# A change to a kernel

A Trainium2 kernel in raw Bass. Each change is traced through the code before it is run; then its result is given, and at the end why.

## The inputs

From the reference program:

~~~python
kernel_name = 'mk_decoder_postln_d1_seqx_r8_7bde76'
~~~

The reference program's inputs, by name, type and shape:

~~~text
x: float32 [8, 128, 512]
ctx_1024: float32 [8, 128, 128]
mask_SxS2_ff0: float32 [128, 128]
L0_attn_in_proj_w: float32 [18560, 512]
L0_attn_conv_w: float32 [10240, 1, 4]
L0_attn_conv_b: float32 [10240]
L0_attn_dt_bias: float32 [128]
L0_attn_A_log: float32 [128]
L0_attn_D: float32 [128]
L0_attn_norm_w: float32 [8192]
L0_attn_out_proj_w: float32 [512, 8192]
L0_ffn_W_gate: float16 [1792, 512]
L0_ffn_W_up: float16 [1792, 512]
L0_ffn_W_down: float16 [512, 1792]
~~~

## The kernel

This version passes the check below. Parts that the changes do not touch are left out, as marked.

~~~python
from contextlib import ExitStack
import numpy as np
import concourse.bass as bass
from concourse import mybir
F32 = mybir.dt.float32
F32R = mybir.dt.float32r
F16 = mybir.dt.float16
BF16 = mybir.dt.bfloat16
ALU = mybir.AluOpType
ACT = mybir.ActivationFunctionType
AX = mybir.AxisListType
P = 128
BATCH = 8
SEQ = 128
HID = 512
TOK = BATCH * SEQ
KD = HID // P
HALF = 512
HB = HALF // SEQ
HEADS = 128
HD = 64
GROUPS = 8
TILES = HEADS * HD // P
TPG = TILES // GROUPS
TPH = 4
TAPS = 4
EPS = 1e-5
NEVER = -3.0e38
GATE0, HS0, B0, C0, DT0 = 0, TILES, 2 * TILES, 2 * TILES + GROUPS, 2 * TILES + 2 * GROUPS
PER = TPG + 1
STEPS = GROUPS * PER
def holds_bc(s):
    return s % PER == 0
def tile_at(s):
    return s - s // PER - 1
def conv_at(s):
    return 2 * s + 2 * ((s + PER - 1) // PER)
KV = 8
REP = 4
AD = 16
FF = 1792
# ... lines 42 to 47 stand in the diff
    cum_dram = nc.dram_tensor("cum_scratch", [HEADS + 2, 2, HALF], F32).ap()
    ctx = ExitStack()
    with ctx:
        def sem(name):
            return ctx.enter_context(nc.semaphore(name))
        def sb(name, shape, dt, stack=ctx):
            return stack.enter_context(nc.sbuf_tensor(name, shape, dt))
        def bank(name):
            return ctx.enter_context(nc.psum_tensor(name, [P, HALF], F32))
        ps_hs = [bank("ps_hs0"), bank("ps_hs1")]
        ps_gate = [bank("ps_gate0"), bank("ps_gate1")]
        ps_tr = ps_gate[1]
        ps_dec = [bank("ps_dec0"), bank("ps_dec1")]
        ps_y = [bank("ps_y0"), bank("ps_y1")]
        acc = sb("acc", [P, BATCH, HID], F32)
# ... lines 63 to 69 left out
        g_acc = sb2("g_acc", [P, BATCH, HID], F32)
# ... lines 71 to 79 left out
        conv = [sb2(f"conv{i}", [P, HB, SEQ], F32) for i in range(2)]
        hs = [sb2(f"hs{i}", [P, BATCH, SEQ], F32) for i in range(2)]
        sg = [sb2(f"sg{i}", [P, BATCH, SEQ], F32) for i in range(2)]
        xdt = sb2("xdt", [P, BATCH, P], F32)
        m_sb = sb2("m_sb", [P, 4, HB, SEQ], F32)
        cum_bc = [sb2(f"cum_bc{i}", [P, 2, HALF], F32) for i in range(2)]
        neg_cum = sb2("neg_cum", [P, BATCH, HEADS], F32)
        cb = sb2("cb", [P, BATCH, SEQ], F32)
        sq_acc = sb2("sq_acc", [P, TOK], F32)
        sq_tmp = sb2("sq_tmp", [P, 2, HALF], F32)
        dt_tok = sb2("dt_tok", [P, BATCH, HEADS], F32)
        cw = sb2("cw", [P, TILES + 2 * GROUPS, TAPS], F32)
        cbias = sb2("cbias", [P, TILES + 2 * GROUPS], F32)
# ... lines 93 to 96 left out
        rstd_g = sb2("rstd_g", [P, BATCH], F32)
        s2.close()
        s3 = ExitStack()
        def sb3(name, shape, dt):
            return sb(name, shape, dt, s3)
        k_rep = sb3("k_rep", [P, BATCH, KD, SEQ], F32)
        v_raw = sb3("v_raw", [P, BATCH, P], F32)
        v_ext = sb3("v_ext", [P, BATCH, KV, VW], F32)
        mask_sb = sb3("mask_sb", [P, SEQ], F32)
        kbd_mask = sb3("kbd_mask", [P, 2, REP], F32)
        k_bd0 = sb3("k_bd0", [P, REP, SEQ], F32)
        sb3("fill_x", [P, 376], F32)
        h_hi = sb3("h_hi", [P, MT, HALF], F32R)
        wd_sb = sb3("wd_sb", [P, MT, HID], F32R)
        sil = sb3("sil", [P, 2, HALF], F32)
        y_out = sb3("y_out", [P, 2, HID], F32)
        h_f = sb3("h_f", [P, 2, HALF], F32)
        wd_raw = sb3("wd_raw", [P, 2, HID], F16)
        sb3("fill_wo", [P, 512], F32)
        q_t = [sb3(f"q_t{i}", [P, KD, SEQ], F32) for i in range(2)]
        k_bd = [k_bd0, sb3("k_bd1", [P, REP, SEQ], F32)]
# ... lines 118 to 130 stand in the diff
        x2_lo = sb3("x2_lo", [P, KD, TOK], F16)
        s3.close()
        s4 = ExitStack()
        h_lo = sb("h_lo", [P, MT, HALF], F32R, s4)
        s4.close()
        S = {n: sem(n) for n in (
            "passed", "id_zero", "ident_ok", "ones_ok", "par_in", "x_in", "xt_in0", "xt_in1",
            "xt_in2", "xt_in3", "x_hi_ok", "x_lo_ok",
# ... lines 139 to 143 left out
            "y_ps", "t_ok", "g_ok", "g_hi_ok", "g_lo_ok", "sq_ok", "sq_add", "wo_in0", "wo_in1", "wo_sc_ok", "wo_hi_ok", "wo_lo_ok",
            "o_ps", "gacc_ok", "ss_ps", "rstd_v", "rstd_root", "rstd_inv", "acc_ok",
            "k_in", "v_in", "m3_in", "m3_neg", "v_zero", "v_ones", "v_ok", "kbd_m", "kbd_ok",
            "st1", "mv1", "var1", "root1", "inv1", "x1_ok", "q_ps", "q_sb",
            "s_ps", "s_max", "p_exp", "pt_ps", "pt_a", "pt_v", "pv_ps", "pvs_ok", "back_ps", "rec_ok", "att_ok",
            "xa_ok", "st2", "mv2", "var2", "root2", "inv2", "x2_ok", "x2_tr", "x2_hi_ok", "x2_lo_ok",
# ... lines 150 to 158 left out
        def need(eng, semaphore, value):
            if value > 0:
                eng.wait_ge(semaphore, value)
# ... lines 162 to 168 left out
        x_raw = g_acc[:, :, :].rearrange("p (k h) s -> p k (h s)", k=KD)
# ... lines 170 to 183 left out
        S_PS = (ps_hs, ps_dec)
        PV_PS = ps_y[0]
        BACK_PS = ps_y[1]
        block = ctx.enter_context(nc.Block())
        @block.sync
        def _(sp):
# ... lines 190 to 215 left out
            sp.dma_start(acc[:, :, :], x_nat.rearrange("(b p) d -> p b d", p=P)).then_inc(S["x_in"], 16)
# ... lines 217 to 244 left out
            sp.dma_start(mask_sb[:, :], attn_mask).then_inc(S["m3_in"], 16)
# ... lines 246 to 259 left out
        def _(pool):
# ... lines 261 to 277 left out
            def keep_causal(t, bh):
                wait_alone(pool, BC_IN[bh], 16 * t + 16)
                part = cum_bc[bh][:, :, :].rearrange("p e (b s) -> p (e b) s", s=SEQ)
                gp.affine_select(out=part, in_=part, compare_op=ALU.is_ge, fill=NEVER, base=0,
                                 pattern=[[0, 2 * HB], [1, SEQ]], channel_multiplier=-1).then_inc(S["bc_ok"], 1)
            def add_square(t, bh):
                wait_alone(pool, S["sq_ok"], 2 * t + bh + 1)
                part = sq_acc[:, bh * HALF:(bh + 1) * HALF]
                if t % TPG == 0:
                    if t:
                        wait_alone(pool, S["ss_ps"], t // TPG)
                    gp.tensor_copy(part, sq_tmp[:, bh, :]).then_inc(S["sq_add"], 1)
                else:
                    pool.wait_ge(S["sq_add"], 2 * t + bh - 1)
                    gp.tensor_tensor(part, part, sq_tmp[:, bh, :], ALU.add).then_inc(S["sq_add"], 1)
# ... lines 293 to 299 left out
            for s in range(STEPS):
# ... lines 301 to 311 left out
                if j == 0 and t:
                    wait_alone(pool, S["o_ps"], BATCH * (t // TPH))
# ... lines 314 to 322 left out
            gp.memset(v_ext[:, :, :, :], 0.0).then_inc(S["v_zero"], 1)
# ... lines 324 to 331 left out
            gp.tensor_tensor(kbd_mask[:, 0, :], kbd_mask[:, 0, :], kbd_mask[:, 1, :], ALU.add).then_inc(S["kbd_m"], 1)
            pool.wait_ge(S["v_zero"], 1)
            gp.memset(v_ext[:, :, :, AD:AD + 1], 1.0).then_inc(S["v_ones"], 1)
# ... lines 335 to 339 left out
            pool.wait_ge(S["k_in"], 16 * 2 * REP)
            for i in range(CHUNKS):
                need(pool, S["s_ps"], 2 * i - 2)
                gp.tensor_tensor(k_bd[i % 2][:, :, :],
                                 k_rep[:, i // KD, i % KD, :].unsqueeze(1).broadcast_to([P, REP, SEQ]),
                                 kbd_mask[:, 0, :].unsqueeze(2).broadcast_to([P, REP, SEQ]),
                                 ALU.mult).then_inc(S["kbd_ok"], 1)
            pool.wait_ge(S["acc_ok"], BATCH * GROUPS)
            pool.wait_ge(S["o_ps"], 2 * BATCH * GROUPS)
# ... lines 349 to 352 left out
        def _(act):
            sc = nc.scalar
            for k in range(KD):
                act.wait_ge(XT_IN[k], 16)
                sc.activation(x_hi[:, k, :], x_raw[:, k, :], ACT.Copy).then_inc(S["x_hi_ok"], 1)
                if k == 0:
                    act.wait_ge(S["wdt_in"], 16)
                    sc.activation(w_hi[1][:, 0], w_raw[1][:, 0], ACT.Copy).then_inc(S["wdt_hi"], 1)
# ... lines 361 to 366 left out
            sc.activation(a_col[:, :], a_col[:, :], ACT.Exp).then_inc(S["a_exp"], 1)
            act.wait_ge(S["dt_dve"], 1)
            sc.activation(dt_u, dt_u, ACT.Exp, scale=-1.0).then_inc(S["dt_act"], 1)
            act.wait_ge(S["dt_dve"], 2)
            sc.activation(dt_l, dt_w, ACT.Ln).then_inc(S["dt_act"], 1)
# ... lines 372 to 375 left out
            def first_tap(s, sub, h):
# ... lines 377 to 383 left out
                sc.activation(flat(conv[h][:, :, :]), (ps_hs, ps_gate)[sub][h][:, :], ACT.Identity,
                              bias=cbias[:, at:at + 1], scale=cw[:, at, TAPS - 1:TAPS]).then_inc(S["c_ok"], 1)
# ... lines 386 to 392 left out
            def silu(s, sub, h):
# ... lines 394 to 396 left out
                sc.activation(half((hs, sg)[sub][s % 2], h), conv[h][:, :, :], ACT.Silu).then_inc(S["silu_ok"], 1)
            def gate(s, h):
                slot_free(s, h)
                act.wait_ge(S["gate_ps"], 2 * s + h + 1)
                sc.activation(flat(half(sg[s % 2], h)), ps_gate[h][:, :], ACT.Silu).then_inc(S["sg_ok"], 1)
            def decay(t, q):
# ... lines 403 to 409 left out
                for b in range(HB):
                    cols = slice(b * SEQ, (b + 1) * SEQ)
                    x = sc.activation(ps_dec[e][:, cols], cum_bc[bh][:, e, cols], ACT.Exp,
                                      bias=neg_cum[:, bh * HB + b, head:head + 1])
                x.then_inc(S["exp_ok"], 1)
            def squares(t, bh):
# ... lines 416 to 419 left out
                sc.activation(sq_tmp[:, bh, :], ps_y[bh][:, :], ACT.Square).then_inc(S["sq_ok"], 1)
            def root_group(g):
                act.wait_ge(S["rstd_v"], g + 1)
                sc.activation(rstd_g[:, :], rstd_g[:, :], ACT.Sqrt).then_inc(S["rstd_root"], 1)
# ... lines 424 to 428 left out
            for s in range(STEPS):
                more = s + 1 < STEPS
# ... lines 431 to 445 left out
                if more:
# ... lines 447 to 449 left out
                if more:
# ... lines 451 to 457 left out
                need(act, S["wo_lo_ok"], t - 1)
                sc.activation(wo_sc[:, t % 2, :], wo_raw[:, t % 2, :], ACT.Copy, scale=nw[:, t:t + 1])\
                    .then_inc(S["wo_sc_ok"], 1)
                if more:
# ... lines 462 to 469 left out
                if more and holds_bc(s + 1):
                    silu(s + 1, 1, 0)
                    silu(s + 1, 1, 1)
            root_group(GROUPS - 1)
            act.wait_ge(S["gate_ps"], 2 * STEPS)
            def root(stage, n, cols):
                act.wait_ge(S[f"var{stage}"], n + 1)
                part = rstd[stage - 1][:, cols]
                sc.activation(part, part, ACT.Sqrt).then_inc(S[f"root{stage}"], 1)
            def keep_queries(b):
                act.wait_ge(S["q_ps"], b + 1)
                need(act, S["s_ps"], 2 * KD * (b - 1))
                sc.activation(q_t[b % 2][:, :, :].rearrange("p k s -> p (k s)"), BACK_PS[:, :], ACT.Copy,
                              scale=-AD ** -0.5).then_inc(S["q_sb"], 1)
            def exponentials(i, par):
# ... lines 485 to 497 stand in the diff
                sc.activation(pvs[n % 2][:, :], PV_PS[:, :], ACT.Copy).then_inc(S["pvs_ok"], 1)
            def x2_high(b, ps):
                act.wait_ge(S["x2_tr"], b + 1)
                sc.activation(x2_hi[:, :, b * SEQ:(b + 1) * SEQ], ps[:, :].rearrange("p (k s) -> p k s", k=KD),
                              ACT.Copy).then_inc(S["x2_hi_ok"], 1)
            root(1, 0, slice(0, HB))
# ... lines 504 to 527 stand in the diff
                need(act, S["h_ok"], i - 1)
                sc.activation(sil[:, i % 2, :], ps_hs[i % 2][:, :], ACT.Silu).then_inc(S["sil_ok"], 1)
                act.wait_ge(S["h_ok"], i + 1)
                sc.activation(h_hi[:, m, :], h_f[:, i % 2, :], ACT.Copy).then_inc(S["h_hi_ok"], 1)
# ... lines 532 to 541 stand in the diff
        def _(dve):
            v = nc.vector
            for k in range(KD):
                dve.wait_ge(S["x_hi_ok"], k + 1)
                v.tensor_tensor(x_lo[:, k, :], x_raw[:, k, :], x_hi[:, k, :].bitcast(F32), ALU.subtract)\
                    .then_inc(S["x_lo_ok"], 1)
            dve.wait_ge(S["dt_act"], 2)
            v.scalar_tensor_tensor(out=dt_u, in0=dt_v, scalar=-1.0, in1=dt_v, op0=ALU.mult, op1=ALU.max)\
                .then_inc(S["dt_dve"], 1)
            dve.wait_ge(S["dt_act"], 3)
            v.tensor_scalar(dt_w, dt_u, 1.0, None, ALU.add).then_inc(S["dt_dve"], 1)
            dve.wait_ge(S["dt_act"], 4)
            v.scalar_tensor_tensor(out=dt_w, in0=dt_w, scalar=-1.0, in1=dt_u, op0=ALU.add, op1=ALU.subtract)\
# ... lines 555 to 558 left out
            v.scalar_tensor_tensor(out=dt_v, in0=dt_v, scalar=0.0, in1=dt_l, op0=ALU.max, op1=ALU.add)\
# ... lines 560 to 564 left out
            v.tensor_scalar(a_col[:, :], a_col[:, :], -1.0, None, ALU.mult).then_inc(S["dt_dve"], 1)
            dve.wait_ge(S["dt_dve"], 7)
            v.tensor_scalar(dt_u, dt_v, a_col[:, 0:1], None, ALU.mult).then_inc(S["dt_dve"], 1)
            dve.wait_ge(S["dt_dve"], 8)
            dve.wait_ge(S["ones_ok"], 1)
            for b in range(BATCH):
                s0, s1 = b * SEQ, (b + 1) * SEQ
                v.tensor_tensor_scan(dt_w[:, s0:s1], ones[:, :], dt_u[:, s0:s1], 0.0, ALU.mult, ALU.add)\
                    .then_inc(S["dt_dve"], 1)
            def taps(s, sub, h):
                c = conv_at(s) + 2 * sub + h
                at = TILES + (0, GROUPS)[sub] + s // PER if holds_bc(s) else tile_at(s)
                dve.wait_ge(S["c_ok"], c + 1)
                for n in range(1, TAPS):
                    src, dst = tap_ap((ps_hs, ps_gate)[sub][h], h, n)
                    if n > 1:
                        dve.wait_ge(S["tap"], 3 * c + n - 1)
                    v.scalar_tensor_tensor(out=dst, in0=src, scalar=cw[:, at, TAPS - 1 - n:TAPS - n], in1=dst,
                                           op0=ALU.mult, op1=ALU.add).then_inc(S["tap"], 1)
            def keep_cb(g, bh):
                dve.wait_ge(S["cb_ps"], 2 * g + bh + 1)
                need(dve, S["m_ok"], 4 * TPG * g)
                v.tensor_copy(flat(half(cb, bh)), ps_dec[bh][:, :]).then_inc(S["cb_sb"], 1)
            def add_group(g, b):
                need(dve, S["acc_ok"], BATCH * (g - 1) + b + 1)
                v.scalar_tensor_tensor(out=acc[:, b, :], in0=g_acc[:, b, :], scalar=rstd_g[:, b:b + 1],
                                       in1=acc[:, b, :], op0=ALU.mult, op1=ALU.add).then_inc(S["acc_ok"], 1)
            def invert_group(g):
                dve.wait_ge(S["rstd_root"], g + 1)
                v.reciprocal(rstd_g[:, :], rstd_g[:, :]).then_inc(S["rstd_inv"], 1)
                dve.wait_ge(S["rstd_inv"], g + 1)
            def scale_dt(t, r):
                dve.wait_ge(S["tr_ok"], 2 * t + r + 1)
                v.tensor_tensor(
# ... lines 599 to 601 left out
                    ALU.mult).then_inc(S["xdt_ok"], 1)
# ... lines 603 to 606 left out
            def combine(t, bh):
# ... lines 608 to 610 left out
                v.scalar_tensor_tensor(out=y, in0=flat(half(hs[slot], bh)), scalar=d_col[:, t:t + 1], in1=y,
                                       op0=ALU.mult, op1=ALU.add).then_inc(S["t_ok"], 1)
                dve.wait_ge(S["t_ok"], 2 * t + bh + 1)
                dve.wait_ge(S["sg_ok"], 2 * t + bh + 1)
                v.tensor_tensor(y, y, flat(half(sg[slot], bh)), ALU.mult).then_inc(S["g_ok"], 1)
            def g_low(t, bh):
# ... lines 617 to 619 left out
                v.tensor_tensor(g_lo[:, t % TPH, cols], ps_y[bh][:, :], g_hi[:, t % TPH, cols].bitcast(F32),
                                ALU.subtract).then_inc(S["g_lo_ok"], 1)
# ... lines 622 to 630 left out
            for s in range(STEPS):
                more = s + 1 < STEPS
                if holds_bc(s):
# ... lines 634 to 637 left out
                    if s == 0:
                        for h in range(2):
                            dve.wait_ge(S["cum_tr"], h + 1)
                            v.tensor_scalar(half(neg_cum, h), ps_y[h][:, :].rearrange("p (b h) -> p b h", b=HB),
                                            -1.0, None, ALU.mult).then_inc(S["neg_cum_ok"], 1)
# ... lines 643 to 659 left out
                if more:
# ... lines 661 to 667 left out
                if not more:
                    break
                first = t % TPG < TPH
                if first and g:
                    invert_group(g - 1)
                for b in range(BATCH):
                    if first and g:
                        add_group(g - 1, b)
                        dve.wait_ge(S["acc_ok"], BATCH * (g - 1) + b + 1)
                    n = BATCH * (t // TPH) + b
                    dve.wait_ge(S["o_ps"], n + 1)
                    need(dve, S["gacc_ok"], n)
                    ps = ps_hs[b % 2][:, :]
                    if first:
                        v.tensor_copy(g_acc[:, b, :], ps).then_inc(S["gacc_ok"], 1)
                    else:
                        v.tensor_tensor(g_acc[:, b, :], g_acc[:, b, :], ps, ALU.add).then_inc(S["gacc_ok"], 1)
# ... lines 685 to 687 left out
                if not first:
                    dve.wait_ge(S["ss_ps"], g + 1)
                    v.tensor_scalar(rstd_g[:, :], ps_y[0][:, 0:BATCH], 1.0 / (TPG * P), EPS, ALU.mult, ALU.add)\
                        .then_inc(S["rstd_v"], 1)
            def row_stats(stage, b):
                v.bn_stats(stats[stage - 1][:, b, :], acc[:, b, :]).then_inc(S[f"st{stage}"], 1)
                dve.wait_ge(S[f"st{stage}"], b + 1)
                v.bn_aggr(mv[stage - 1][:, b, :], stats[stage - 1][:, b, :]).then_inc(S[f"mv{stage}"], 1)
            def variances(stage, n, cols):
                dve.wait_ge(S[f"mv{stage}"], cols.stop)
                v.tensor_scalar(rstd[stage - 1][:, cols], mv[stage - 1][:, cols, 1], EPS, None, ALU.add)\
                    .then_inc(S[f"var{stage}"], 1)
            def inverses(stage, n, cols):
                dve.wait_ge(S[f"root{stage}"], n + 1)
                v.reciprocal(rstd[stage - 1][:, cols], rstd[stage - 1][:, cols]).then_inc(S[f"inv{stage}"], 1)
                dve.wait_ge(S[f"inv{stage}"], n + 1)
# ... lines 704 to 758 stand in the diff
                dve.wait_ge(S["back_ps"], n + 1)
                v.reciprocal(rec[:, o], heads[:, :, :, AD:AD + 1]).then_inc(S["rec_ok"], 1)
                dve.wait_ge(S["rec_ok"], n + 1)
                need(dve, S["xa_ok"], n - 1)
                v.tensor_tensor(att[:, o, :].rearrange("p (j r d) -> p r j d", r=REP, d=AD), heads[:, :, :, 0:AD],
                                rec[:, o].broadcast_to([P, REP, REP, AD]), ALU.mult).then_inc(S["att_ok"], 1)
                dve.wait_ge(S["att_ok"], n + 1)
                cols = slice(o * 256, (o + 1) * 256)
                v.tensor_tensor(acc[:, b, cols], acc[:, b, cols], att[:, o, :], ALU.add).then_inc(S["xa_ok"], 1)
            def batch_done(b):
                attended(b, 1)
                dve.wait_ge(S["xa_ok"], 2 * b + 2)
                row_stats(2, b)
            def x2_low(b, ps):
                dve.wait_ge(S["x2_hi_ok"], b + 1)
# ... lines 774 to 808 stand in the diff
            for hf in range(2):
                for m in range(MT):
                    i = hf * MT + m
                    dve.wait_ge(S["sil_ok"], i + 1)
                    dve.wait_ge(S["up4_ps"], i + 1)
                    need(dve, S["h_lo_ok"], i - 1)
# ... lines 815 to 836 stand in the diff
                    v.tensor_tensor(acc[:, n, :], acc[:, n, :], ps_y[n % 2][:, :], ALU.add).then_inc(S["r_ok"], 1)
                    dve.wait_ge(S["r_ok"], n + 1)
                    row_stats(3, n)
                    variances(3, n, slice(n, n + 1))
                    inverses(3, n, slice(n, n + 1))
                    need(dve, Y_ST[n % 2], 16 * (n // 2))
                    normed(3, n, y_out[:, n % 2, :]).then_inc(S["y_ok"], 1)
        @block.tensor
        def _(pe):
            def heads(s, h):
                project(pe, ps_hs[h], s % 2, 0, h).then_inc(S["hs_ps"], 1)
            def gates(s, h):
                project(pe, ps_gate[h], s % 2, 1, h).then_inc(S["gate_ps"], 1)
# ... lines 850 to 856 left out
            def cb_products(s):
                g = s // PER
                for bh in range(2):
                    pe.wait_ge(S["silu_ok"], conv_at(s) + 2 + bh + 1)
                    need(pe, S["m_ok"], 4 * TPG * g)
                    for b in range(bh * HB, (bh + 1) * HB):
                        mm = pe.matmul(ps_dec[bh][:, (b % HB) * SEQ:(b % HB + 1) * SEQ], hs[s % 2][:, b, :],
                                       sg[s % 2][:, b, :], start=True, stop=True)
                    mm.then_inc(S["cb_ps"], 1)
            def turn_all(src, done):
                for h in range(2):
                    for b in range(HB):
                        at = (h * HB + b) * SEQ
                        mm = pe.transpose(ps_y[h][:, b * P:(b + 1) * P], src[:, at:at + SEQ], ident[:, :])
                    mm.then_inc(S[done], 1)
            def transposes(s, r):
                t = tile_at(s)
                pe.wait_ge(S["silu_ok"], conv_at(s) + r + 1)
                need(pe, S["g_lo_ok"], 2 * t + r - 1)
                for b in range(HB):
                    mm = pe.transpose(ps_y[r][:, b * P:(b + 1) * P], hs[s % 2][:, r * HB + b, :], ident[:, :])
                mm.then_inc(S["tr_ok"], 1)
            def outputs(t, bh):
                pe.wait_ge(S["m_ok"], 4 * t + 2 * bh + 2)
                pe.wait_ge(S["xdt_ok"], 2 * t + bh + 1)
                for b in range(HB):
                    for e in range(2):
                        mm = pe.matmul(ps_y[bh][e * HD:(e + 1) * HD, b * SEQ:(b + 1) * SEQ],
                                       xdt[:, bh * HB + b, e * HD:(e + 1) * HD], m_sb[:, 2 * bh + e, b, :],
                                       start=True, stop=True)
                mm.then_inc(S["y_ps"], 1)
# ... lines 888 to 893 left out
            def square_sums(t):
                pe.wait_ge(S["sq_add"], 2 * t + 2)
                for b in range(BATCH):
                    mm = pe.matmul(ps_y[0][:, b:b + 1], sq_acc[:, b * SEQ:(b + 1) * SEQ], ones[:, 0:1],
                                   start=True, stop=True)
                mm.then_inc(S["ss_ps"], 1)
            pe.wait_ge(S["wdt_lo"], 1)
            for k in range(KD):
                pe.wait_ge(S["x_lo_ok"], k + 1)
                for h in range(2):
                    mm = project(pe, ps_y[h], 1, 0, h, (k,))
                    if k == KD - 1:
                        mm.then_inc(S["ps_dt"], 1)
# ... lines 907 to 911 left out
            for s in range(STEPS):
                more = s + 1 < STEPS
# ... lines 914 to 936 left out
                g = t // TPG
# ... lines 938 to 941 left out
                if more:
                    if j == 0:
                        need(pe, S["gacc_ok"], done)
                    heads(s + 1, 0)
                    heads(s + 1, 1)
                if t % TPG == 0:
                    need(pe, S["rstd_v"], g)
                transposes(s, 0)
                if more:
# ... lines 951 to 954 left out
                if more:
# ... lines 956 to 958 left out
                if j < TPH - 1:
                    continue
                if more:
                    free_hs(s + 1)
                pe.wait_ge(S["g_lo_ok"], 2 * t)
                pe.wait_ge(S["wo_lo_ok"], t)
                for b in range(2):
# ... lines 966 to 971 stand in the diff
                    if b >= 2:
                        pe.wait_ge(S["gacc_ok"], done + b - 1)
# ... lines 974 to 984 stand in the diff
            def scores(i):
                b, c = i // KD, i % KD
                pe.wait_ge(S["q_sb"], b + 1)
                pe.wait_ge(S["kbd_ok"], i + 1)
                need(pe, S["s_max"], 2 * (i - 2) + 2)
                for par in range(2):
                    rows = slice(64 * par, 64 * par + 64)
                    pe.matmul(S_PS[i % 2][par][:, :], q_t[b % 2][rows, c, :],
                              k_bd[i % 2][rows, :, :].rearrange("p r t -> p (r t)"), start=True, stop=True)\
                        .then_inc(S["s_ps"], 1)
            def turn_probs(i):
                for par in range(2):
# ... lines 997 to 1022 stand in the diff
            def turn_x2(b, ps):
                pe.wait_ge(S["x2_ok"], b + 1)
                for k in range(KD):
                    mm = pe.transpose(ps[:, k * P:(k + 1) * P], acc[:, b, k * P:(k + 1) * P], ident[:, :])
                mm.then_inc(S["x2_tr"], 1)
            turn_queries(0)
# ... lines 1029 to 1053 stand in the diff
                    need(pe, S["h_ok"], i - 1)
                    for k in range(KD):
                        for part, x2 in enumerate((x2_hi, x2_lo)):
                            mm = pe.matmul(ps[i % 2][:, :], w[:, m, k * P:(k + 1) * P],
# ... lines 1058 to 1085 stand in the diff
                    if n == 0:
                        pe.wait_ge(S["pvs_ok"], 2 * BATCH)
                    if n == 1:
                        pe.wait_ge(S["att_ok"], 2 * BATCH)
                    need(pe, S["r_ok"], n - 1)
                    for m in range(MT):
                        if b == 0:
                            pe.wait_ge(S["h_lo_ok"], hf * MT + m + 1)
                        for part, hh in enumerate((h_hi, h_lo)):
                            mm = pe.matmul(ps_y[b % 2][:, :], hh[:, m, b * SEQ:(b + 1) * SEQ], wd_sb[:, m, :],
                                           start=(m == 0 and part == 0), stop=(m == MT - 1 and part == 1))
                    mm.then_inc(S["dn_ps"], 1)
def kernel(x, ctx_1024, mask_SxS2_ff0, L0_attn_in_proj_w, L0_attn_conv_w, L0_attn_conv_b, L0_attn_dt_bias, L0_attn_A_log,
# ... lines 1099 to 1104 left out
    conv_tiles = TILES + 2 * GROUPS
    arrays = {
# ... lines 1107 to 1119 left out
        "w_gate": lay(np.asarray(L0_ffn_W_gate).reshape(MT, P, KD, P).transpose(3, 0, 2, 1).reshape(P, MT, HID)),
        "w_up": lay(np.asarray(L0_ffn_W_up).reshape(MT, P, KD, P).transpose(3, 0, 2, 1).reshape(P, MT, HID)),
        "w_down": lay(np.asarray(L0_ffn_W_down).T.reshape(MT, P, HID)),
# ... lines 1123 to 1126 left out
    out = nc.dram_tensor("out", [BATCH, SEQ, HID], F32, kind="ExternalOutput").ap()
# ... lines 1128 to 1130 left out
~~~

## The check

Each version is built for the chip and then run in the instruction-level simulator with its race detector on. The run must end, and the outputs must be finite and agree with the reference within bounds. A version can fail by a data race, a semaphore race, a deadlock, NaN or inf, wrong values, a read of memory that it has not written, or a refusal by the build. The simulator fills memory that was never written with NaN and refuses most reads of bytes that still belong to an earlier tile.

## Change 1, to the kernel above

~~~diff
--- before.py
+++ after.py
@@ -42,6 +42,7 @@
 MT = FF // P
 CHUNKS = BATCH * KD
 VW = 32
+X2_STEPS = (27, 29, 31, 33)
 FAR = 3.0e38
 def build(nc, x_nat, x_t, w_in, conv_w, conv_b, dt_bias, a_log, d_skip, norm_w, w_out, ctx_nat, ctx_t, attn_mask,
           w_gate, w_up, w_down, out):
@@ -118,13 +119,15 @@
         pvs = [sb3(f"pvs{i}", [P, HALF], F32) for i in range(2)]
         att = sb3("att", [P, 2, 256], F32)
         rec = sb3("rec", [P, 2, REP, REP, 1], F32)
-        neg_max = sb3("neg_max", [P, 2, 2 * REP], F32)
+        neg_max = sb3("neg_max", [P, 3, 2 * REP], F32)
         stats = [sb3(f"stats{i}", [P, BATCH, 6], F32) for i in range(3)]
         mv = [sb3(f"mv{i}", [P, BATCH, 2], F32) for i in range(3)]
         rstd = [sb3(f"rstd{i}", [P, BATCH], F32) for i in range(3)]
-        sb3("fill_w", [P, 2664], F32)
-        pr = [sb3(f"pr{i}", [P, 2 * REP, SEQ], F32) for i in range(2)]
-        pr_t = [sb3(f"pr_t{i}", [P, 2, HALF], F32) for i in range(2)]
+        pr2 = sb3("pr2", [P, 2 * REP, SEQ], F32)
+        pr_t2 = sb3("pr_t2", [P, 2, HALF], F32)
+        sb3("fill_w", [P, 752], F32)
+        pr = [sb3(f"pr{i}", [P, 2 * REP, SEQ], F32) for i in range(2)] + [pr2]
+        pr_t = [sb3(f"pr_t{i}", [P, 2, HALF], F32) for i in range(2)] + [pr_t2]
         wg_sb = sb3("wg_sb", [P, MT, HID], F16)
         wu_sb = sb3("wu_sb", [P, MT, HID], F16)
         x2_hi = sb3("x2_hi", [P, KD, TOK], F16)
@@ -485,13 +488,13 @@
                 act.wait_ge(S["s_max"], 2 * i + par + 1)
                 for r in range(REP):
                     n = par * REP + r
-                    e = sc.activation(pr[i % 2][:, n, :], pr[i % 2][:, n, :], ACT.Exp, scale=-1.0,
-                                      bias=neg_max[:, i % 2, n:n + 1])
+                    e = sc.activation(pr[i % 3][:, n, :], pr[i % 3][:, n, :], ACT.Exp, scale=-1.0,
+                                      bias=neg_max[:, i % 3, n:n + 1])
                 e.then_inc(S["p_exp"], 1)
             def keep_turned(i):
                 act.wait_ge(S["pt_ps"], 2 * i + 1)
-                need(act, S["pv_ps"], 2 * (i - 2) + 1)
-                sc.activation(pr_t[i % 2][:, 0, :], ps_gate[0][:, :], ACT.Copy).then_inc(S["pt_a"], 1)
+                need(act, S["pv_ps"], 2 * (i - 3) + 2)
+                sc.activation(pr_t[i % 3][:, 0, :], ps_gate[0][:, :], ACT.Copy).then_inc(S["pt_a"], 1)
             def keep_values(n):
                 act.wait_ge(S["pv_ps"], 4 * n + 4)
                 need(act, S["back_ps"], n - 1)
@@ -504,24 +507,21 @@
             keep_queries(0)
             root(1, 1, slice(HB, BATCH))
             act.wait_ge(S["g_ok"], 2 * TILES)
-            for i in range(CHUNKS + 2):
-                b, c = i // KD, i % KD
-                if i < CHUNKS:
-                    exponentials(i, 0)
-                if 1 <= i <= CHUNKS:
-                    keep_turned(i - 1)
-                if i < CHUNKS:
-                    exponentials(i, 1)
-                if i >= 3 and i % 2:
-                    keep_values((i - 3) // 2)
-                if c == 3 and b + 1 < BATCH:
-                    keep_queries(b + 1)
-                if i == 4 * HB + 3:
+            for i in range(1, CHUNKS + 3):
+                if 0 <= i - 3 < CHUNKS:
+                    keep_turned(i - 3)
+                if i % KD == 1 and i // KD + 1 < BATCH:
+                    keep_queries(i // KD + 1)
+                if i - 1 < CHUNKS:
+                    exponentials(i - 1, 0)
+                if i % 2 == 0 and i >= 6:
+                    keep_values((i - 6) // 2)
+                if i - 1 < CHUNKS:
+                    exponentials(i - 1, 1)
+                if i == 23:
                     root(2, 0, slice(0, HB))
-                if c == 1 and HB < b < BATCH:
-                    x2_high(b - HB - 1, BACK_PS)
-                if i == CHUNKS - 1:
-                    x2_high(HB - 1, BACK_PS)
+                if i in X2_STEPS:
+                    x2_high(X2_STEPS.index(i), BACK_PS)
             def hidden(hf, m):
                 i = hf * MT + m
                 act.wait_ge(S["gate4_ps"], i + 1)
@@ -532,10 +532,12 @@
             for hf in range(2):
                 for m in range(MT):
                     hidden(hf, m)
-                    if hf == 0 and m == 1:
+                    if hf == 0 and m == 0:
+                        keep_values(2 * BATCH - 1)
+                    if hf == 0 and m == 3:
                         root(2, 1, slice(HB, BATCH))
-                    if hf == 0 and HB <= m < 2 * HB:
-                        x2_high(m, ps_gate[m % 2])
+                    if hf == 0 and 6 <= m < 6 + HB:
+                        x2_high(m - 6 + HB, ps_gate[m % 2])
                 for n in range(hf * HB, hf * HB + HB):
                     root(3, n, slice(n, n + 1))
         @block.vector
@@ -704,55 +706,54 @@
             def normed(stage, b, dst):
                 return v.tensor_scalar(dst, acc[:, b, :], mv[stage - 1][:, b, 0:1], rstd[stage - 1][:, b:b + 1],
                                        ALU.subtract, ALU.mult)
-            def last_group(b):
-                add_group(GROUPS - 1, b)
-                dve.wait_ge(S["acc_ok"], BATCH * (GROUPS - 1) + b + 1)
-                row_stats(1, b)
             first_half, second_half = slice(0, HB), slice(HB, BATCH)
             dve.wait_ge(S["gate_ps"], 2 * STEPS)
             dve.wait_ge(S["w_lo_ok"], STEPS)
+            def first_part(b):
+                add_group(GROUPS - 1, b)
+            def second_part(b):
+                dve.wait_ge(S["o_ps"], BATCH * (2 * GROUPS - 1) + b + 1)
+                dve.wait_ge(S["acc_ok"], BATCH * (GROUPS - 1) + b + 1)
+                v.scalar_tensor_tensor(out=acc[:, b, :], in0=ps_hs[b % 2][:, :], scalar=rstd_g[:, b:b + 1],
+                                       in1=acc[:, b, :], op0=ALU.mult, op1=ALU.add).then_inc(S["gacc_ok"], 1)
+                dve.wait_ge(S["gacc_ok"], BATCH * (2 * GROUPS - 1) + b + 1)
+                row_stats(1, b)
+            dve.wait_ge(S["ss_ps"], GROUPS)
+            v.tensor_scalar(rstd_g[:, :], ps_y[0][:, 0:BATCH], 1.0 / (TPG * P), EPS, ALU.mult, ALU.add)\
+                .then_inc(S["rstd_v"], 1)
+            dve.wait_ge(S["m3_in"], 16)
+            v.tensor_scalar(mask_sb[:, :], mask_sb[:, :], -1.0, None, ALU.mult).then_inc(S["m3_neg"], 1)
+            dve.wait_ge(S["gacc_ok"], BATCH * (2 * GROUPS - 1))
+            invert_group(GROUPS - 1)
+            first_part(0)
+            first_part(1)
             for b in range(BATCH):
-                n = BATCH * (2 * GROUPS - 1) + b
-                dve.wait_ge(S["o_ps"], n + 1)
-                dve.wait_ge(S["gacc_ok"], n)
-                v.tensor_tensor(g_acc[:, b, :], g_acc[:, b, :], ps_hs[b % 2][:, :], ALU.add).then_inc(S["gacc_ok"], 1)
-                if b == 1:
-                    dve.wait_ge(S["ss_ps"], GROUPS)
-                    v.tensor_scalar(rstd_g[:, :], ps_y[0][:, 0:BATCH], 1.0 / (TPG * P), EPS, ALU.mult, ALU.add)\
-                        .then_inc(S["rstd_v"], 1)
-                if b == 2:
-                    invert_group(GROUPS - 1)
+                second_part(b)
+                if b + 2 < BATCH:
+                    first_part(b + 2)
                 if b == 4:
-                    dve.wait_ge(S["m3_in"], 16)
-                    v.tensor_scalar(mask_sb[:, :], mask_sb[:, :], -1.0, None, ALU.mult).then_inc(S["m3_neg"], 1)
-                if 2 <= b < 7:
-                    dve.wait_ge(S["gacc_ok"], n)
-                    last_group(b - 2)
+                    variances(1, 0, first_half)
                 if b == 5:
-                    variances(1, 0, first_half)
-                if b == 6:
                     inverses(1, 0, first_half)
-                    normed(1, 0, acc[:, 0, :]).then_inc(S["x1_ok"], 1)
-            dve.wait_ge(S["gacc_ok"], 2 * BATCH * GROUPS)
-            for b in range(5, BATCH):
-                last_group(b)
+                    for n in range(2):
+                        normed(1, n, acc[:, n, :]).then_inc(S["x1_ok"], 1)
             variances(1, 1, second_half)
             dve.wait_ge(S["m3_neg"], 1)
             dve.wait_ge(S["silu_ok"], conv_at(STEPS - 1) + 2)
             dve.wait_ge(S["tr_ok"], 2 * TILES)
             def masked(i, par):
                 dve.wait_ge(S["s_ps"], 2 * i + par + 1)
-                need(dve, S["pt_ps"], 2 * (i - 2) + par + 1)
+                need(dve, S["pt_ps"], 2 * (i - 3) + par + 1)
                 for r in range(REP):
                     n = par * REP + r
                     last = v.tensor_tensor_reduce(
-                        out=pr[i % 2][:, n, :], in0=S_PS[i % 2][par][:, r * SEQ:(r + 1) * SEQ], in1=mask_sb[:, :],
-                        scale=1.0, scalar=FAR, op0=ALU.add, op1=ALU.min, accum_out=neg_max[:, i % 2, n:n + 1])
+                        out=pr[i % 3][:, n, :], in0=S_PS[i % 2][par][:, r * SEQ:(r + 1) * SEQ], in1=mask_sb[:, :],
+                        scale=1.0, scalar=FAR, op0=ALU.add, op1=ALU.min, accum_out=neg_max[:, i % 3, n:n + 1])
                 last.then_inc(S["s_max"], 1)
             def keep_turned(i):
                 dve.wait_ge(S["pt_ps"], 2 * i + 2)
-                need(dve, S["pv_ps"], 2 * (i - 2) + 2)
-                v.tensor_copy(pr_t[i % 2][:, 1, :], ps_gate[1][:, :]).then_inc(S["pt_v"], 1)
+                need(dve, S["pv_ps"], 2 * (i - 3) + 2)
+                v.tensor_copy(pr_t[i % 3][:, 1, :], ps_gate[1][:, :]).then_inc(S["pt_v"], 1)
             def attended(b, o):
                 n = 2 * b + o
                 heads = BACK_PS[:, :].rearrange("p (r j d) -> p r j d", r=REP, d=VW)
@@ -774,35 +775,33 @@
                 cols = slice(b * SEQ, (b + 1) * SEQ)
                 v.tensor_tensor(x2_lo[:, :, cols], ps[:, :].rearrange("p (k s) -> p k s", k=KD), x2_hi[:, :, cols],
                                 ALU.subtract).then_inc(S["x2_lo_ok"], 1)
-            for i in range(CHUNKS + 1):
-                b, c = i // KD, i % KD
+            for i in range(CHUNKS + 3):
+                if i >= 3:
+                    keep_turned(i - 3)
                 if i < CHUNKS:
                     masked(i, 0)
-                if i >= 1:
-                    keep_turned(i - 1)
-                if i < CHUNKS:
                     masked(i, 1)
-                if c == 0 and b >= 1:
-                    attended(b - 1, 0)
-                if i == KD:
+                if i == 9:
                     inverses(1, 1, second_half)
-                if c == 2 and b >= 1:
-                    batch_done(b - 1)
-                    if b == HB:
+                if i % 2 == 0 and i >= 8:
+                    n = (i - 8) // 2
+                    if n % 2:
+                        batch_done(n // 2)
+                    else:
+                        attended(n // 2, 0)
+                    if n == BATCH - 1:
                         variances(2, 0, first_half)
-                if c == 2 and b + 1 < BATCH:
-                    dve.wait_ge(S["mv1"], b + 2)
-                    normed(1, b + 1, acc[:, b + 1, :]).then_inc(S["x1_ok"], 1)
-                if i == KD * HB + 3:
+                if (i + 1) % KD == 0 and (i + 1) // KD + 1 < BATCH:
+                    b = (i + 1) // KD + 1
+                    dve.wait_ge(S["mv1"], b + 1)
+                    normed(1, b, acc[:, b, :]).then_inc(S["x1_ok"], 1)
+                if i == 24:
                     inverses(2, 0, first_half)
-                if c == 0 and HB < b < BATCH:
-                    normed(2, b - HB - 1, acc[:, b - HB - 1, :]).then_inc(S["x2_ok"], 1)
-                if i == CHUNKS - 2:
-                    normed(2, HB - 1, acc[:, HB - 1, :]).then_inc(S["x2_ok"], 1)
-                if c == 1 and HB < b < BATCH:
-                    x2_low(b - HB - 1, BACK_PS)
-                if i == CHUNKS - 1:
-                    x2_low(HB - 1, BACK_PS)
+                if i + 2 in X2_STEPS:
+                    b = X2_STEPS.index(i + 2)
+                    normed(2, b, acc[:, b, :]).then_inc(S["x2_ok"], 1)
+                if i in X2_STEPS:
+                    x2_low(X2_STEPS.index(i), BACK_PS)
             dve.wait_ge(S["kbd_ok"], CHUNKS)
             dve.wait_ge(S["o_ps"], 2 * BATCH * GROUPS)
             dve.wait_ge(S["wo_lo_ok"], TILES)
@@ -815,22 +814,24 @@
                     v.tensor_tensor(h_f[:, i % 2, :], sil[:, i % 2, :], ps_dec[i % 2][:, :], ALU.mult)\
                         .then_inc(S["h_ok"], 1)
                     dve.wait_ge(S["h_hi_ok"], i + 1)
-                    if i == 0:
+                    if i == 10:
                         dve.wait_ge(S["pv_ps"], 2 * CHUNKS)
                     v.tensor_tensor(h_lo[:, m, :], h_f[:, i % 2, :], h_hi[:, m, :].bitcast(F32), ALU.subtract)\
                         .then_inc(S["h_lo_ok"], 1)
                     if hf:
                         continue
                     if m == 0:
+                        attended(BATCH - 1, 0)
+                    if m == 2:
                         batch_done(BATCH - 1)
                         variances(2, 1, second_half)
-                    if m == 2:
+                    if m == 4:
                         inverses(2, 1, second_half)
-                    if m in (2, 3):
-                        for b in range(2 * m, 2 * m + 2):
+                    if m in (4, 5):
+                        for b in range(2 * m - 4, 2 * m - 2):
                             normed(2, b, acc[:, b, :]).then_inc(S["x2_ok"], 1)
-                    if HB <= m < 2 * HB:
-                        x2_low(m, ps_gate[m % 2])
+                    if 6 <= m < 6 + HB:
+                        x2_low(m - 6 + HB, ps_gate[m % 2])
                 for n in range(hf * HB, hf * HB + HB):
                     dve.wait_ge(S["dn_ps"], n + 1)
                     dve.wait_ge(S["x2_ok"], n + 1)
@@ -966,6 +967,8 @@
                     for n in range(TPH - 1):
                         out_products(b, n)
                 pe.wait_ge(S["wo_lo_ok"], t + 1)
+                if not more:
+                    square_sums(t)
                 for b in range(BATCH):
                     if b % HB == 0:
                         pe.wait_ge(S["g_lo_ok"], 2 * t + 1 + b // HB)
@@ -974,11 +977,14 @@
                         for n in range(TPH - 1):
                             out_products(b, n)
                     out_products(b, TPH - 1).then_inc(S["o_ps"], 1)
-                    if t % TPG == TPG - 1 and b == (BATCH - 1 if more else 1):
+                    if t % TPG == TPG - 1 and more and b == BATCH - 1:
                         square_sums(t)
             def turn_queries(b):
                 pe.wait_ge(S["x1_ok"], b + 1)
-                need(pe, S["att_ok"], 2 * (b - 1))
+                if b >= 3:
+                    pe.wait_ge(S["att_ok"], 2 * b - 5)
+                else:
+                    need(pe, S["q_sb"], b)
                 for k in range(KD):
                     mm = pe.transpose(BACK_PS[:, k * P:(k + 1) * P], acc[:, b, k * P:(k + 1) * P], ident[:, :])
                 mm.then_inc(S["q_ps"], 1)
@@ -997,26 +1003,28 @@
                     pe.wait_ge(S["p_exp"], 2 * i + par + 1)
                     need(pe, S[("pt_a", "pt_v")[par]], i)
                     for r in range(REP):
-                        mm = pe.transpose(ps_gate[par][:, r * SEQ:(r + 1) * SEQ], pr[i % 2][:, par * REP + r, :],
+                        mm = pe.transpose(ps_gate[par][:, r * SEQ:(r + 1) * SEQ], pr[i % 3][:, par * REP + r, :],
                                           ident[:, :])
                     mm.then_inc(S["pt_ps"], 1)
-            def values(i):
-                b, c = i // KD, i % KD
-                need(pe, S["pvs_ok"], i // 2)
-                for par in range(2):
-                    j = 2 * (c % 2) + par
-                    pe.wait_ge(S[("pt_a", "pt_v")[par]], i + 1)
-                    pe.matmul(PV_PS[VW * j:VW * (j + 1), :], v_ext[:, b, 2 * c + par, :], pr_t[i % 2][:, par, :],
+            def values(n):
+                need(pe, S["pvs_ok"], n)
+                pe.wait_ge(S["pt_a"], 2 * n + 2)
+                pe.wait_ge(S["pt_v"], 2 * n + 2)
+                b = n // 2
+                for j in range(KD):
+                    i = 2 * n + j // 2
+                    pe.matmul(PV_PS[VW * j:VW * (j + 1), :], v_ext[:, b, KD * (n % 2) + j, :], pr_t[i % 3][:, j % 2, :],
                               start=True, stop=True).then_inc(S["pv_ps"], 1)
-            def turn_values(b, o):
-                n = 2 * b + o
+            def turn_values(n):
                 pe.wait_ge(S["pvs_ok"], n + 1)
-                if o == 0:
-                    pe.wait_ge(S["q_sb"], min(b + 2, BATCH))
-                    need(pe, S["x2_lo_ok"], HB if b == BATCH - 1 else 0)
+                i = 2 * n + 6
+                if i % KD == 0 and i // KD + 1 < BATCH:
+                    pe.wait_ge(S["q_sb"], i // KD + 2)
+                elif i + 1 in X2_STEPS:
+                    pe.wait_ge(S["x2_hi_ok"], X2_STEPS.index(i + 1) + 1)
+                    pe.wait_ge(S["x2_lo_ok"], X2_STEPS.index(i + 1) + 1)
                 else:
-                    pe.wait_ge(S["att_ok"], n)
-                    need(pe, S["x2_lo_ok"], b - HB + 1 if b < BATCH - 1 else HB)
+                    need(pe, S["att_ok"], n)
                 for r in range(REP):
                     mm = pe.transpose(BACK_PS[:, r * SEQ:(r + 1) * SEQ], pvs[n % 2][:, r * SEQ:(r + 1) * SEQ], ident[:, :])
                 mm.then_inc(S["back_ps"], 1)
@@ -1029,25 +1037,21 @@
             pe.wait_ge(S["gacc_ok"], 2 * BATCH * GROUPS)
             pe.wait_ge(S["v_ok"], 1)
             pe.wait_ge(S["rstd_v"], GROUPS)
-            for i in range(CHUNKS):
-                b, c = i // KD, i % KD
-                scores(i)
-                if c == 0 and b:
-                    turn_values(b - 1, 0)
-                if c == 2 and b:
-                    turn_values(b - 1, 1)
-                if i >= 1:
-                    turn_probs(i - 1)
+            scores(0)
+            for i in range(CHUNKS + 2):
+                if i + 1 < CHUNKS:
+                    scores(i + 1)
+                if i % 2 and i >= 5:
+                    values((i - 5) // 2)
                 if i >= 2:
-                    values(i - 2)
-                if c == 3 and b + 1 < BATCH:
-                    turn_queries(b + 1)
-                if c == 1 and HB < b < BATCH:
-                    pe.wait_ge(S["att_ok"], 2 * b - 1)
-                    turn_x2(b - HB - 1, BACK_PS)
-                if i == CHUNKS - 1:
-                    pe.wait_ge(S["att_ok"], 2 * b)
-                    turn_x2(HB - 1, BACK_PS)
+                    turn_probs(i - 2)
+                if i % 2 and i >= 7:
+                    turn_values((i - 7) // 2)
+                if i % KD == 0 and i // KD + 1 < BATCH:
+                    turn_queries(i // KD + 1)
+                if i + 1 in X2_STEPS:
+                    pe.wait_ge(S["att_ok"], (i - 8) // 2 + 1)
+                    turn_x2(X2_STEPS.index(i + 1), BACK_PS)
             def hidden(hf, m):
                 i = hf * MT + m
                 for w, ps, done in ((wg_sb, ps_hs, "gate4_ps"), (wu_sb, ps_dec, "up4_ps")):
@@ -1058,28 +1062,27 @@
                                            x2[:, k, hf * HALF:(hf + 1) * HALF],
                                            start=(k == 0 and part == 0), stop=(k == KD - 1 and part == 1))
                     mm.then_inc(S[done], 1)
-            turn_probs(CHUNKS - 1)
-            values(CHUNKS - 2)
-            turn_values(BATCH - 1, 0)
             pe.wait_ge(S["s_max"], 2 * CHUNKS)
             pe.wait_ge(S["x2_lo_ok"], HB)
             pe.wait_ge(S["wg_in"], 16)
             pe.wait_ge(S["wu_in"], 16)
             hidden(0, 0)
-            values(CHUNKS - 1)
+            values(2 * BATCH - 1)
             hidden(0, 1)
-            turn_values(BATCH - 1, 1)
+            turn_values(2 * BATCH - 2)
+            hidden(0, 2)
+            turn_values(2 * BATCH - 1)
             for hf in range(2):
                 if hf:
                     pe.wait_ge(S["x2_lo_ok"], BATCH)
-                for m in range(2 * (1 - hf), MT):
+                for m in range(3 * (1 - hf), MT):
                     hidden(hf, m)
-                    if hf == 0 and HB <= m < 2 * HB:
-                        if m < HB + 2:
+                    if hf == 0 and 6 <= m < 6 + HB:
+                        if m < 8:
                             pe.wait_ge(S[("pt_a", "pt_v")[m % 2]], CHUNKS)
                         else:
-                            pe.wait_ge(S["x2_lo_ok"], m - 1)
-                        turn_x2(m, ps_gate[m % 2])
+                            pe.wait_ge(S["x2_lo_ok"], m - 3)
+                        turn_x2(m - 6 + HB, ps_gate[m % 2])
                 pe.wait_ge(S["wd_ok"], MT)
                 for b in range(HB):
                     n = hf * HB + b
~~~

### Trace

**Step 1. Inventory.**
- Constants: `X2_STEPS = (27, 29, 31, 33)`.
- SBUF: `neg_max` gets 3 slots. `pr2` and `pr_t2` are new, `fill_w` goes 2664 -> 752, and `pr`, `pr_t` get 3 slots.
- ACT: `% 3` slots; `pv_ps` wait 2*(i-3)+2; new loop 1..34; `keep_values(15)` and the x2 tail move.
- DVE: the last group is split into `first_part`/`second_part`; new loop 0..34; the `pv_ps` wait moves to i == 10; the tail is re-timed.
- PE: the last `square_sums(t)` moves ahead of the out products; `values(n)` works on pairs; `turn_values(n)`, `turn_queries`, `turn_x2` are re-timed; tail.

**Step 2. Space and aliases.** In floats, s3 before `fill_w` was 29960 and is now 29968. Then pr2 ends at 30992, pr_t2 at 32016, fill at 32768, pr at 34816, pr_t at 36864, wg at 40448, wu at 44032, x2_hi at 46080, x2_lo at 48128. The end was 47984, so growth is 576 bytes. That is 192512 bytes, and `acc` adds 16384, giving 208896 against about 208 KiB. The other outer tensors are in omitted lines, so the total cannot be formed. The roughly 3,900 remaining bytes are ample for a 128-column identity, ones and small columns, if that is all they hold.
Do pr2/pr_t2 overwrite live s2 data? Their neighbours by offset are omitted. Before `masked(2, ...)`, DVE has waited for all `o_ps`, `gate_ps` 2*STEPS, `w_lo_ok`, `silu_ok` and `tr_ok`. These cover PE readers of weights, g_hi/g_lo and wo buffers. ACT writes pr_t2 only after `pt_ps` of chunk 2, later still.

**Step 3. Last group arithmetic.** Previously acc += rstd*(g_acc + ps). Now `first_part` adds rstd*g_acc and `second_part` adds rstd*ps_hs. Same value. `second_part(b)` waits `o_ps` 120+b+1 and `acc_ok` 56+b+1; first_part(b) runs two trips earlier. Its stt increments `gacc_ok`, which PE uses as the bank release; the count still ends at 128 and `acc_ok` at 64. In `variances(1, 0, ...)` at b == 4, mv1 reaches 5, at least 4. The operands are one PSUM and one SBUF tensor, legal on VectorE.

**Step 4. Early `square_sums(t)`.** It writes ps_y[0] columns 0:8 before PE waits `g_lo_ok` 2t+1, after `sq_add` 2t+2 and `wo_lo_ok` t+1. DVE `g_low(t, 0)` reads ps_y[0]. Can both overlap? `sq_add` follows `sq_ok`, which follows ACT `squares`. The waits of `squares` (416-419) and the DVE order of g_low (661-667) are omitted. Two engines must not read one bank together, so squares(t,0) and g_low(t,0) are presumably ordered somehow. If squares follows g_low, or wo_low follows g_low, the write is ordered. The printed lines neither close nor convict this; it remains the main doubt. No circular wait arises: sq_add does not depend on the last out products by any printed line. DVE reads the sums after `ss_ps`, and PE later waits `rstd_v` GROUPS before `values` overwrites the bank.

**Step 5. Mask negation.** DVE now waits `m3_in` before trip 0. The DMA's own gates are omitted; no printed line makes it depend on a later DVE increment.

**Step 6. Three slots.** masked(i) waits `pt_ps` 2(i-3)+par+1, so chunk i-3 is read out by PE, which itself waited p_exp; thus pr and neg_max are free. keep_turned(i) waits `pv_ps` 2(i-3)+2. With values(n) giving four increments in the order j = 0..3, chunk k ends at 2k+2, so both halves of chunk i-3 are consumed. PE reads `pr_t[i % 3]` after pt_a, pt_v >= 2n+2.

**Step 7. Progress, first and middle.** PE step 0: scores(0), scores(1), turn_queries(1) on q_sb 1 and x1_ok 2. Step 2: turn_probs(0). Step 5: values(0) needs pt 2, from ACT/DVE step 4, which need pt_ps of chunk 1 from PE step 3. General: PE step i needs keep_turned(i-3), first in ACT/DVE step i, needing turn_probs(i-3) in PE step i-1 and pv_ps of chunk i-6. For even i-6 = 2n that values runs at PE step 2n+5 = i-1. masked(i) needs scores(i) from PE step i-1; exponentials(i-1) needs DVE step i-1. No cycle.

**Step 8. BACK_PS.** turn_queries(b) runs at step 4(b-1). For b = 3, step 8, the last turn_values is n = 0 at step 7, and the wait is att_ok 1. For b = 7, step 24, the last is n = 8 and the wait is 9. turn_values(1) at step 9 follows query 3 and waits q_sb 4. turn_values(0) at step 7 has no direct wait, but scores(8) on PE just before it waited q_sb 3, so query 2 is out of the bank. turn_x2(0) at step 26 waits att_ok 10; the last is n = 9. turn_values(10) at step 27 waits x2_hi_ok 1 and x2_lo_ok 1; n = 13 waits 4. turn_values(14) waits att_ok 14, supplied at DVE i = 34.

**Step 9. Norms.** normed(1,2) at DVE 3 precedes PE step 4; normed(1,4) at 11 follows inverses at 9. batch_done(3) falls at DVE 22, variances there, ACT root at 23, inverses at 24, normed(2,0) at 25, PE turn at 26, x2_high at ACT 27, x2_low at DVE 27. keep_queries(7) is at ACT 25, after PE 24.

**Step 10. Tail.** values(15) follows hidden(0,0) and needs pvs_ok 15 from ACT 34. keep_values(15) gives pvs_ok 16 after ACT m = 0. attended(7,0) at DVE m = 0 needs turn_values(14), after hidden(0,1), whose need on h_ok is zero. hidden(0,2) needs h_ok 1, already issued. batch_done(7) at m = 2 needs turn_values(15), after hidden(0,2). Root at ACT m = 3, inverses at DVE m = 4, normed 4..7 at m = 4, 5, turns at m = 6..9. For m = 8 PE waits x2_lo_ok 5, for 9 it waits 6: the right banks.

**Step 11. h_lo over v_ext.** With the s3 base shared, h_lo slot m starts at 512m. k_rep ends at 4096, v_raw at 5120, v_ext at 7168. Slot 10 is the first on v_ext, exactly where `if i == 10` waits pv_ps 64. Slots 0..7 are covered by kbd_ok 32, and slots 8, 9 by v_ok through earlier PE work.

**Step 12. Weighing.** The counts, slots and bank hand-overs close, and the pipeline has no cycle. The riskiest access is the early write to ps_y[0]; its printed guard is `pe.wait_ge(S["sq_add"], 2 * t + 2)`, whose upstream waits are unseen. A data race there is the leading alternative, but no printed line establishes it. The forecast is that the version passes.

Verdict before the run: it passes the check (chance of passing: 72 in 100).

### Result

The version failed with a data race.

~~~text
PsumBankConflict: PSUM bank conflict (core 0): PE WRITE(ps_y0) and the earlier DVE READ(ps_y0) both use PSUM bank 6, partitions 0-31, and nothing orders them: the earlier instruction is DVE instruction #1477 and engine PE is only synchronized with DVE instructions through #1476.
Prior Instruction I-10344 : DVE TensorTensor wait:S[sq_ok]>=127 out=[dt.float32r@g_lo_set+3072:[[4096, 128], [1, 512]]] in=[dt.float32@ps_y0_set:[[512, 128], [1, 512]], dt.float32@g_hi_set+3072:[[4096, 128], [1, 512]]] op=AluOpType.subtract  update:S[g_lo_ok]++1
Current Instruction I-19052 :  PE Matmult wait:S[sq_add]>=128 out=[dt.float32@ps_y0_set:[[512, 128], [1, 1]]] in=[dt.float32@ones_set:[[128, 128], [1, 1]], dt.float32@sq_acc_set:[[1024, 128], [1, 128]]] start_tensor_calc=True stop_tensor_calc=True tile_size=(128, 128) tile_position=(0, 0) 
~~~

## Trying a fix

Step 4 names this pair. The DVE read is `g_low(63, 0)` (`sq_ok` >= 127), the PE write `square_sums(63)` (`sq_add` >= 128), both in `ps_y0`. The moved call precedes PE's `g_lo_ok` wait; it needs that wait, 2 * t + 1 = 127, first.

~~~diff
--- before.py
+++ after.py
@@ -969,4 +969,5 @@
                 pe.wait_ge(S["wo_lo_ok"], t + 1)
                 if not more:
+                    pe.wait_ge(S["g_lo_ok"], 2 * t + 1)
                     square_sums(t)
                 for b in range(BATCH):
~~~

The 127th `g_lo_ok` increment comes from the conflicting read itself, so PE's write follows it. The trip for b == 0 already waits for that count, and no printed tail work supplies `g_low`, so no new circle is expected. The sums still precede the out products. Space and counts stay. The remaining risk is a second fault hidden so far: the left-out gate behind `m3_in`, or an alias of `pr2` or `pr_t2`. Chance of passing: 88 in 100.

The patched version passed the check.

The pass confirms that the early sums may follow `g_lo_ok` 127, and no circle appeared, as the try expected; the patched version was not run on a chip. The patch cures the fault. The try's "The sums still precede the out products" is too wide: `out_products(b, n)` for b 0 and 1 and n 0 to 2 stands in front of the wait for `wo_lo_ok` t + 1, so the sums precede only the products of the loop over b that follows. The call of `g_low(63, 0)` stands in left-out lines; that DVE reaches it before its wait for `ss_ps` GROUPS is borne out by the run that ended. Calling `square_sums` inside the b == 0 trip, after its own wait, would do too.

## Why change 1 failed

The rule is that of the Trainium skill's PSUM page: a TensorE write and a VectorE read may not meet in one bank and quadrant. Before the change the last call stood at b == 1, behind the b == 0 wait `2 * t + 1 + b // HB`. On a chip an overlap raises PSUM_COLLISION with bad reads, and an earlier write also destroys columns 0 to 7 before `g_lo` is formed.

The trace in hindsight. Step 4 reached the right pair and then let it go with "presumably ordered somehow" and two rescues. For "If squares follows g_low" the message shows the reverse: g_low waits for `sq_ok`. The other, that the wo low part follows g_low, fails too: PE had already waited for `wo_lo_ok` t + 1 and still did not know of the read.

The printed code gave the stronger test. `transposes` waits for `g_lo_ok`, not `sq_add`, before it overwrites ps_y. Setting the old placement beside the new one shows that the move left PE with only `pe.wait_ge(S["g_lo_ok"], 2 * t)`, one count short. The waits inside `g_low` and `squares` are left out, but the lost release was in print.

Step 12 then called `sq_add` the guard of the access, though the message shows that its chain leaves out `g_low(63, 0)`, and turned a missing proof of order into a forecast of a pass. Its "The counts, slots and bank hand-overs close" was false: the hand-over of ps_y[0] from that read to `square_sums(63)` did not close.

To carry over. When a PSUM write moves ahead of a wait, list every access by another engine to that bank and quadrant that may still be unfinished, and require that the write be ordered after each, by a wait on its own count or through a chain that follows it. A semaphore from one reader's chain does not by itself release the bank for a second reader that branches off it.
